# Two attention stages, then a routed expert feed-forward with layer norms

A Trainium2 kernel in raw Bass, and a series of changes to it. Each change is traced through the code, then its result is given.

The kernel handles 16 pairs of sequences, 512 tokens each, in one hardware loop that every engine walks with the same list of steps: stage A (attention with rotary positions), stage B (causal attention) and stage M (top-two expert routing and the expert layers). The sync engine moves data, the tensor engine does transposes and matmuls into two small PSUM slots (`d_ps`) and two large ones (`a_ps`), the vector engine drains `d_ps`, the scalar engine drains `a_ps`, and Pool does elementwise SBUF arithmetic and the causal masking of `pt`. Queries and keys are split into high and low fp16 parts and packed by DMA into `qp` and `kz`; row maxima enter the score matmul as extra rows. Order comes from hand-placed semaphores: those in `counted` start at 1, except `summed` at 2 and `pv_done` at 4, and `t(per, k)` gives the threshold i * per + k + 1 for pair i. The rings `d_full`/`d_free` and `a_full`/`a_free` count PSUM slots across all stages.

## The inputs

The reference program's inputs, by name, type and shape:

~~~text
L0_attn_x: float32 [32, 256, 128]
L0_attn_qkv_w: float32 [384, 128]
L0_attn_qkv_b: float32 [384]
L0_attn_proj_w: float32 [128, 128]
L0_attn_proj_b: float32 [128]
L0_ffn_ln1_w: float32 [128]
L0_ffn_c_attn_w: float32 [128, 384]
L0_ffn_c_proj_w: float32 [128, 128]
L0_ffn_ln2_w: float32 [128]
L0_ffn_router_w: float32 [128, 8]
L0_ffn_w1: float32 [128, 2048]
L0_ffn_w2: float32 [2048, 128]
~~~

## The kernel

This version passes the check below.

~~~python
import numpy as np
import concourse.bass as bass
from concourse import mybir
from contextlib import ExitStack
C = 128
SEQ, T = 32, 256
H, HD = 16, 8
E, F = 8, 256
P = 128
QUADS, J = 4, 4
PAIR = 2 * T
PAIRS = SEQ * T // PAIR
TILES = PAIR // P
NF = E * F // P
DATA = 3 * 32
ROWS = DATA + H
MSCALE = 64.0
MASKED = 60000.0
DIAG = 1024.0
EPS = 1e-5
SCALE = HD ** -0.5
class Ring:
    def __init__(self, slots, base):
        self.slots, self.base, self.used = slots, base, 0
    def next(self):
        i = self.used
        self.used += 1
        return i % self.slots, self.base + (i + 1)
class Turn:
    def __init__(self, i, off):
        self.i, self.off = i, off
    def __call__(self, per, k):
        return self.i * per + (self.off * per + k + 1)
    def raw(self, per, k):
        return self.i * per + (self.off * per + k)
    def index(self):
        return self.i + self.off if self.off else self.i
def stage_steps():
    def attention(s):
        steps = []
        def maxima(b):
            return [(s, "max", b, q) for q in range(QUADS)] + [(s, "mt", b)]
        def weights(b):
            out = []
            for u in range(8):
                out.append((s, "exp", b, u))
                if u >= 2:
                    out.append((s, "pv", b, u - 2))
                if u == 6:
                    out.append((s, "uev", b, 0))
            return out + [(s, "pv", b, 6), (s, "pv", b, 7), (s, "uev", b, 1), (s, "ut", b, 0), (s, "ut", b, 1)]
        steps += maxima(0)
        steps += merge([weights(0), maxima(1)])
        steps += weights(1)
        return steps + [(s, "ot"), (s, "proj")]
    a = [("A", "in"), ("A", "qkv"), ("A", "pack")] + attention("A") + [("A", "ln")]
    b = [("B", "ln"), ("B", "in"), ("B", "qkv"), ("B", "pack")] + attention("B")
    m = [("M", "ln"), ("M", "in"), ("M", "logits"), ("M", "route1"), ("M", "e2"), ("M", "route2")]
    m += [("M", "up", c) for c in range(NF // 2)]
    m += [("M", "down", t, g) for t in range(TILES) for g in range(2)]
    m += [("M", "out")]
    return {"A": a, "B": b, "M": m}
def merge(lists):
    keyed = []
    for n, steps in enumerate(lists):
        keyed += [((k + 0.5) / len(steps), n, k, s) for k, s in enumerate(steps)]
    return [x[3] for x in sorted(keyed, key=lambda x: x[:3])]
D_UNITS = {"A": 46, "B": 36, "M": 10}
PACKS = 16 * (3 + 3 * J)
A_UNITS = {"A": 16, "B": 16, "M": 8}
def sections():
    stages = stage_steps()
    out = []
    for lo, hi, offs in SECTIONS:
        lists = [stages[s] for s in "MBA" if s in offs]
        out.append((lo, hi, offs, interleave(lists)))
    return out
SECTIONS = [(0, PAIRS, {"A": 0, "B": 0, "M": 0})]
def interleave(lists):
    return [x for l in lists[::-1] for x in l]
def program(nc, x, w_a, b_cols, bv_row, proj_a, pb_row, ln1, w_b, proj_b, ln2, router, w1, w2,
            ident, rope, mask, ones_rows, out):
    f32, f16 = mybir.dt.float32, mybir.dt.float16
    ALU, ACT, AX = mybir.AluOpType, mybir.ActivationFunctionType, mybir.AxisListType
    x_v = x.rearrange("(n t p) c -> n p t c", t=TILES, p=P)
    out_v = out.rearrange("(n t p) c -> n p t c", t=TILES, p=P)
    ctx = ExitStack()
    with ctx:
        def sb(name, shape, dt=f32):
            return ctx.enter_context(nc.sbuf_tensor(name, shape, dt))
        def sem(name):
            return ctx.enter_context(nc.semaphore(name))
        hid = sb("hid", [P, NF, PAIR])
        wa_f = hid[:, 0:2, :].rearrange("p a n -> p (a n)")[:, 0:5 * C].rearrange("p (g c) -> p g c", g=5)
        wb_f = hid[:, 2, 0:3 * C].rearrange("p (g c) -> p g c", g=3)
        rt_f = hid[:, 3, 0:E]
        w1_f = hid[:, 4:4 + E * F // PAIR, :].rearrange("p a n -> p (a n)")
        wa = sb("wa", [P, 2, 5, C], f16)
        wb = sb("wb", [P, 2, 3, C], f16)
        w1s = sb("w1s", [P, 2, E * F], f16)
        w2s = sb("w2s", [P, NF, C])
        rts = sb("rts", [P, 2, E], f16)
        projs = {"A": sb("proj_as", [P, C]), "B": sb("proj_bs", [P, C])}
        bcol = sb("bcol", [P, 4])
        bv = sb("bv", [P, C])
        pb = sb("pb", [P, C])
        lnw = {"B": sb("ln1s", [P, 1]), "M": sb("ln2s", [P, 1])}
        idf = sb("idf", [P, P])
        big = sb("big", [P, P], f16)
        ropes = sb("ropes", [P, 2, T])
        masks = sb("masks", [P, P], f16)
        epsc = sb("epsc", [P, TILES])
        halfc = sb("halfc", [P, TILES])
        order = sb("order", [P, TILES, E])
        L = {}
        for s in "AB":
            L[s] = dict(
                xs=sb(f"xs{s}", [P, 2, PAIR], f16),
                qs=sb(f"qs{s}", [P, 2, 2, PAIR], f16),
                qp=sb(f"qp{s}", [P, QUADS, PAIR], f16),
                kz=sb(f"kz{s}", [P, QUADS, J, PAIR], f16),
                v=sb(f"v{s}", [P, TILES, H, 32]),
                mx=sb(f"mx{s}", [P, 2, 2, H]),
                mt=sb(f"mt{s}", [H, 2, T], f16),
                pt=sb(f"pt{s}", [P, 4, J, T]),
                u=sb(f"u{s}", [P, QUADS, T]),
                rec=sb(f"rec{s}", [P, 2, H]),
                o=sb(f"o{s}", [P, TILES, C]),
                scratch=nc.dram_tensor(f"scratch{s}", [2, 2, P, PAIR], f16, kind="Internal").ap(),
            )
            L[s]["ot"] = L[s]["o"][:, :, :].rearrange("p t c -> p (t c)")
        xin = sb("xin", [P, TILES, C])
        xpb = sb("xpb", [P, TILES, C])
        rot = sb("rot", [P, 4, PAIR])
        ya = sb("ya", [P, TILES, C])
        x1 = sb("x1", [P, TILES, C])
        zb = sb("zb", [P, TILES, C])
        x2 = sb("x2", [P, TILES, C])
        x12 = sb("x12", [P, TILES, C])
        zm = sb("zm", [P, TILES, C])
        xsm = sb("xsm", [P, 2, PAIR], f16)
        tmp = sb("tmp", [P, 2, 4, C])
        part = sb("part", [P, 2, C])
        half = sb("half", [P, C])
        acc = sb("acc", [P, TILES, C])
        yout = zm
        stats = {k: sb(f"stats{k}", [P, TILES, 6]) for k in ("a", "b", "m", "o")}
        mv = {k: sb(f"mv{k}", [P, TILES, 2]) for k in ("a", "b", "m", "o")}
        ve = {k: sb(f"ve{k}", [P, TILES]) for k in ("a", "b", "m", "o")}
        rstd = {k: sb(f"rstd{k}", [P, TILES]) for k in ("a", "b", "m", "o")}
        lg = sb("lg", [P, TILES, E])
        best = sb("best", [P, 2, TILES])
        eq = sb("eq", [P, TILES, E])
        turn_ = sb("turn_", [P, TILES])
        sel = sb("sel", [P, 2, TILES, E])
        rest = sb("rest", [P, TILES, E])
        diff = sb("diff", [P, TILES])
        ed = sb("ed", [P, TILES])
        den = sb("den", [P, TILES])
        wts = sb("wts", [P, 2, TILES])
        gsel = sb("gsel", [P, 2, TILES, E])
        gate = sb("gate", [P, TILES, E])
        d_ps = [ctx.enter_context(nc.psum_tensor(f"d_ps{i}", [P, 512], f32)) for i in range(2)]
        a_ps = [ctx.enter_context(nc.psum_tensor(f"a_ps{i}", [P, 1024], f32)) for i in range(2)]
        u_ps = {s: ctx.enter_context(nc.psum_tensor(f"u_ps{s}", [P, 2, T], f32)) for s in "AB"}
        loaded = sem("loaded")
        rows_set = sem("rows_set")
        wait_carried = sem("wait_carried")
        consts = sem("consts")
        zeroed = sem("zeroed")
        split_w = sem("split_w")
        d_full, d_free = sem("d_full"), sem("d_free")
        a_full, a_free = sem("a_full"), sem("a_free")
        counted = []
        def csem(name):
            counted.append(sem(name))
            return counted[-1]
        x_loaded = csem("x_loaded")
        xpb_done = csem("xpb_done")
        rot_done = csem("rot_done")
        out_stored = csem("out_stored")
        out_done = csem("out_done")
        x1_done, x2_done = csem("x1_done"), csem("x2_done")
        S = {}
        for s in "AB":
            S[s] = {k: csem(f"{k}_{s}") for k in (
                "xs_done",
                "split_done",
                "stored",
                "packed",
                "v_done",
                "mx_done",
                "mt_done",
                "exp_done",
                "pv_done",
                "u_done",
                "o_done",
                "ot_done",
            )}
            S[s]["mrows"] = [csem(f"mrows{b}_{s}") for b in range(2)]
        x12_done = csem("x12_done")
        masked = csem("masked")
        z_done = {s: csem(f"z_done{s}") for s in "BM"}
        stats_done = {k: csem(f"stats_done_{k}") for k in ("a", "b", "m", "o")}
        rstd_done = {k: csem(f"rstd_done_{k}") for k in ("a", "b", "m", "o")}
        xsm_done = csem("xsm_done")
        diff_done, ed_done, gate_done = csem("diff_done"), csem("ed_done"), csem("gate_done")
        hid_done = csem("hid_done")
        gated = csem("gated")
        summed = csem("summed")
        dve_link = {s: sem(f"dve_link_{s}") for s in "ABM"}
        pool_link = {s: sem(f"pool_link_{s}") for s in "ABM"}
        DVE_LINKS = {"A": 7, "B": 9, "M": 19}
        POOL_LINKS = {"A": 5, "B": 1, "M": 18}
        N_LOADS = 15
        plan = sections()
        class Now:
            def __init__(self, i, lo, offs, base, links=None):
                self.turn = {s: Turn(i, o) for s, o in offs.items()}
                nd = sum(D_UNITS[s] for s in offs)
                na = sum(A_UNITS[s] for s in offs)
                if isinstance(i, int):
                    self.d, self.a = Ring(2, base[0]), Ring(2, base[1])
                else:
                    self.d, self.a = Ring(2, i * nd + (base[0] - lo * nd)), Ring(2, i * na + (base[1] - lo * na))
                self.per, self.k = links, {s: 0 for s in offs}
            def link(self, s):
                self.k[s] += 1
                return self.turn[s].raw(self.per[s], self.k[s])
            def end(self):
                for s, k in self.k.items():
                    assert self.per is None or k == self.per[s], (s, k, self.per[s])
        def walk(eng, do, links=None):
            base = [0, 0]
            for lo, hi, offs, steps in plan:
                def turn(i):
                    now = Now(i, lo, offs, tuple(base), links)
                    for step in steps:
                        do(now, *step)
                    now.end()
                if hi - lo == 1:
                    turn(lo)
                else:
                    with eng.Fori(lo, hi) as i:
                        turn(i)
                base[0] += (hi - lo) * sum(D_UNITS[s] for s in offs)
                base[1] += (hi - lo) * sum(A_UNITS[s] for s in offs)
        block = ctx.enter_context(nc.Block())
        @block.sync
        def _(sp):
            for dst, src in ((wa_f, w_a), (bcol[:, :], b_cols), (wb_f, w_b),
                             (idf[:, :], ident), (ropes[:, :, :], rope), (bv[:, :], bv_row.partition_broadcast(P)),
                             (pb[:, :], pb_row.partition_broadcast(P)), (projs["A"][:, :], proj_a),
                             (masks[:, :], mask), (lnw["B"][:, :], ln1), (projs["B"][:, :], proj_b),
                             (lnw["M"][:, :], ln2), (rt_f, router), (w1_f, w1),
                             (w2s[:, :, :], w2)):
                sp.dma_start(dst, src).then_inc(loaded, 16)
            sp.wait_ge(zeroed, 2)
            for s in "AB":
                sp.dma_start(L[s]["kz"][DATA:ROWS, :, :, :], ones_rows).then_inc(rows_set, 16)
            def do(now, s, step, *args):
                t = now.turn[s]
                if (s, step) == ("A", "in"):
                    sp.wait_ge(S["A"]["xs_done"], t(1, 0))
                    sp.wait_ge(xpb_done, t(1, 0))
                    sp.dma_start(xin[:, :, :], x_v[t.index(), :, :, :]).then_inc(x_loaded, 16)
                if step == "pack":
                    B, Z = L[s], S[s]
                    sp.wait_ge(Z["packed"], t(PACKS, 0))
                    for w in range(2):
                        sp.wait_ge(Z["split_done"], t(2, w + 1))
                        sp.dma_start(B["scratch"][w].rearrange("h p n -> p h n"), B["qs"][:, w, :, :]).then_inc(Z["stored"], 16)
                    sp.wait_ge(Z["pv_done"], t(16, 3))
                    sp.wait_ge(Z["stored"], t(32, 32))
                    q_src, k_src = B["scratch"][0], B["scratch"][1]
                    for c, h in ((0, 0), (1, 0), (2, 1)):
                        sp.dma_start(B["qp"][32 * c:32 * c + 32, :, :],
                                     q_src[h].rearrange("(q r) n -> r q n", q=QUADS)).then_inc(Z["packed"], 16)
                    for c, h in ((0, 0), (1, 1), (2, 0)):
                        for j in range(J):
                            r = 32 * c + HD * j
                            sp.dma_start(B["kz"][r:r + HD, :, j, :],
                                         k_src[h].rearrange("(q j d) n -> j d q n", q=QUADS, j=J)[j]).then_inc(Z["packed"], 16)
                if step == "mt":
                    b, = args
                    sp.wait_ge(S[s]["mt_done"], t(2, b + 1))
                    for q in range(QUADS):
                        sp.dma_start(L[s]["qp"][DATA:ROWS, q, b * T:(b + 1) * T], L[s]["mt"][:, b, :]).then_inc(S[s]["mrows"][b], 16)
                if step == "out":
                    sp.wait_ge(out_done, t(1, 1))
                    sp.dma_start(out_v[t.index(), :, :, :], yout[:, :, :]).then_inc(out_stored, 16)
            for q in counted[0::4]:
                sp.sem_inc(q, 1)
            walk(sp, do)
            sp.wait_ge(out_stored, 1 + 16 * PAIRS)
        @block.gpsimd
        def _(pool):
            for q in counted[1::4]:
                pool.sem_inc(q, 1)
            pool.sem_inc(summed, 1)
            for s in "AB":
                pool.sem_inc(S[s]["pv_done"], 3)
            pool.memset(epsc[:, :], EPS).then_inc(consts, 1)
            pool.memset(halfc[:, :], -0.5).then_inc(consts, 1)
            for e in range(E):
                pool.memset(order[:, :, e:e + 1], float(E - e))
            pool.memset(L["A"]["v"][:, :, :, :], 0.0).then_inc(consts, 1)
            pool.memset(L["B"]["v"][:, :, :, :], 0.0).then_inc(consts, 1)
            pool.wait_ge(consts, 4)
            for s in "AB":
                pool.memset(L[s]["v"][:, :, :, HD:HD + 1], 1.0).then_inc(consts, 1)
            pool.wait_ge(loaded, 16 * N_LOADS)
            pool.tensor_scalar(big[:, :], idf[:, :], DIAG, 0.0, ALU.mult, ALU.add).then_inc(consts, 1)
            def do(now, s, step, *args):
                t = now.turn[s]
                def rsqrt(k, per_pair_credit=True):
                    pool.wait_ge(stats_done[k], t(1, 1))
                    pool.tensor_tensor(ve[k][:, :], mv[k][:, :, 1], epsc[:, :], ALU.add).then_inc(pool_link[s], 1)
                    pool.wait_ge(pool_link[s], now.link(s))
                    pool.tensor_tensor(rstd[k][:, :], ve[k][:, :], halfc[:, :], ALU.pow).then_inc(rstd_done[k], 1)
                if (s, step) == ("A", "in"):
                    pool.wait_ge(x_loaded, t(16, 16))
                    pool.wait_ge(x1_done, t(1, 0))
                    pool.tensor_tensor(xpb[:, :, :], xin[:, :, :], pb[:, :].unsqueeze(1).to_broadcast([P, TILES, C]), ALU.add).then_inc(xpb_done, 1)
                if (s, step) == ("A", "qkv"):
                    for w in range(2):
                        pool.wait_ge(rot_done, t(4, 2 * w + 2))
                        pool.wait_ge(S["A"]["stored"], t(32, 0))
                        pool.tensor_tensor(L["A"]["qs"][:, w, 0, :], rot[:, 2 * w, :], rot[:, 2 * w + 1, :], ALU.add).then_inc(pool_link["A"], 1)
                        pool.wait_ge(pool_link["A"], now.link("A"))
                        pool.tensor_tensor(rot[:, 2 * w, :], rot[:, 2 * w, :], rot[:, 2 * w + 1, :], ALU.add).then_inc(pool_link["A"], 1)
                        pool.wait_ge(pool_link["A"], now.link("A"))
                        pool.tensor_tensor(L["A"]["qs"][:, w, 1, :], rot[:, 2 * w, :], L["A"]["qs"][:, w, 0, :], ALU.subtract).then_inc(S["A"]["split_done"], 1)
                if (s, step) == ("A", "ln"):
                    rsqrt("a")
                if (s, step) == ("B", "ln"):
                    rsqrt("b")
                if (s, step) == ("M", "ln"):
                    rsqrt("m")
                if (s, step) == ("M", "out"):
                    rsqrt("o")
                if (s, step) == ("B", "proj"):
                    pool.wait_ge(x2_done, t(1, 1))
                    pool.tensor_tensor(x12[:, :, :], x2[:, :, :], x1[:, :, :], ALU.add).then_inc(x12_done, 1)
                if (s, step) == ("B", "exp"):
                    b, u = args
                    kt = u % 2
                    pool.wait_ge(S["B"]["exp_done"], t(16, 8 * b + u + 1))
                    pool.sem_inc(wait_carried, 1)
                    v = L["B"]["pt"][:, u % 4, :, kt * P:(kt + 1) * P]
                    pool.affine_select(out=v, in_=v, pattern=[[0, J], [1, P]], compare_op=ALU.is_ge, fill=0.0,
                                       base=0, channel_multiplier=-1).then_inc(masked, 1)
                if (s, step) == ("M", "down"):
                    tile, g = args
                    n = 2 * tile + g
                    pool.wait_ge(gated, t(8, n + 1))
                    if n == 0:
                        pool.wait_ge(out_done, t(1, 0))
                        pool.wait_ge(x12_done, t(1, 1))
                    tm = tmp[:, n % 2]
                    pool.tensor_tensor(part[:, :, :], tm[:, 0:2, :], tm[:, 2:4, :], ALU.add).then_inc(pool_link["M"], 1)
                    pool.wait_ge(pool_link["M"], now.link("M"))
                    pool.tensor_tensor(half[:, :], part[:, 0, :], part[:, 1, :], ALU.add).then_inc(pool_link["M"], 1)
                    pool.wait_ge(pool_link["M"], now.link("M"))
                    pool.tensor_tensor(acc[:, tile, :], half[:, :], x12[:, tile, :] if g == 0 else acc[:, tile, :], ALU.add).then_inc(summed, 1)
                    pool.wait_ge(summed, t(8, n + 2))
            walk(pool, do, {"A": POOL_LINKS["A"], "B": POOL_LINKS["B"], "M": POOL_LINKS["M"]})
        @block.scalar
        def _(act):
            for q in counted[2::4]:
                act.sem_inc(q, 1)
            act.sem_inc(a_free, 2)
            def do(now, s, step, *args):
                t = now.turn[s]
                if step == "exp":
                    b, u = args
                    B, Z = L[s], S[s]
                    slot, count = now.a.next()
                    n = 8 * b + u
                    act.wait_ge(a_full, count)
                    act.wait_ge(Z["pv_done"], t(16, n))
                    if s == "B" and u % 2:
                        dst, src = B["pt"][:, u % 4, :, P:T], a_ps[slot][:, 0:J * P].rearrange("p (j n) -> p j n", j=J)
                    else:
                        dst, src = B["pt"][:, u % 4, :, :], a_ps[slot][:, :].rearrange("p (j n) -> p j n", j=J)
                    act.activation(dst, src, ACT.Exp, scale=SCALE).then_inc(Z["exp_done"], 1)
                    act.wait_ge(Z["exp_done"], t(16, n + 1))
                    act.sem_inc(a_free, 1)
                if step == "uev":
                    b, half_ = args
                    B, Z = L[s], S[s]
                    act.wait_ge(Z["pv_done"], t(16, 8 * b + 4 * half_ + 4 + 3))
                    act.wait_ge(Z["o_done"], t(4, 2 * b))
                    act.activation(B["u"][:, 2 * half_:2 * half_ + 2, :], u_ps[s][:, :, :], ACT.Copy).then_inc(Z["u_done"], 1)
                if step == "e2":
                    act.wait_ge(diff_done, t(1, 1))
                    act.wait_ge(gate_done, t(1, 0))
                    act.activation(ed[:, :], diff[:, :], ACT.Exp).then_inc(ed_done, 1)
                if step == "up":
                    c, = args
                    slot, count = now.a.next()
                    act.wait_ge(a_full, count)
                    if c == 0:
                        act.wait_ge(gated, t(8, 0))
                    act.activation(hid[:, 2 * c:2 * c + 2, :], a_ps[slot][:, :].rearrange("p (c n) -> p c n", c=2), ACT.Gelu).then_inc(hid_done, 1)
                    act.wait_ge(hid_done, t(8, c + 1))
                    act.sem_inc(a_free, 1)
            walk(act, do)
        @block.tensor
        def _(pe):
            for q in counted[3::4]:
                pe.sem_inc(q, 1)
            pe.wait_ge(loaded, 16 * N_LOADS)
            pe.wait_ge(rows_set, 32)
            pe.wait_ge(consts, 7)
            pe.wait_ge(split_w, 8)
            def three(dst, wide, moving):
                for n, (a, b) in enumerate(((0, 0), (1, 0), (0, 1))):
                    last = pe.matmul(dst, wide(a), moving(b), start=n == 0, stop=n == 2)
                return last
            def turned(now, src):
                slot, count = now.d.next()
                pe.wait_ge(d_free, count)
                for i in range(TILES):
                    last = pe.transpose(d_ps[slot][:, i * P:(i + 1) * P], src[:, i, :], idf[:, :])
                last.then_inc(d_full, 1)
            def do(now, s, step, *args):
                t = now.turn[s]
                if step == "in":
                    if s == "A":
                        pe.wait_ge(x_loaded, t(16, 16))
                        turned(now, xin)
                    else:
                        pe.wait_ge(z_done[s], t(1, 1))
                        turned(now, zb if s == "B" else zm)
                if step == "qkv":
                    xs, w = L[s]["xs"], wa if s == "A" else wb
                    pe.wait_ge(S[s]["xs_done"], t(1, 1))
                    n_t = 4 if s == "A" else 2
                    for g in range(n_t):
                        slot, count = now.d.next()
                        pe.wait_ge(d_free, count)
                        three(d_ps[slot][:, :], lambda a: w[:, a, g, :], lambda b: xs[:, b, :]).then_inc(d_full, 1)
                    slot, count = now.d.next()
                    pe.wait_ge(d_free, count)
                    for i in range(TILES):
                        last = three(d_ps[slot][:, i * P:(i + 1) * P], lambda a: xs[:, a, i * P:(i + 1) * P],
                                     lambda b: w[:, b, n_t, :])
                    last.then_inc(d_full, 1)
                if step == "max":
                    b, q = args
                    B = L[s]
                    if b == 0 and q == 0:
                        pe.wait_ge(S[s]["packed"], t(PACKS, PACKS))
                    for qt in range(2):
                        at = b * T + qt * P
                        wide = B["qp"][0:DATA, q, at:at + P]
                        if s == "B" and qt == 0:
                            slot, count = now.d.next()
                            pe.wait_ge(d_free, count)
                            pe.matmul(d_ps[slot][:, :], wide, B["kz"][0:DATA, q, :, b * T:b * T + P], start=True, stop=False)
                            pe.matmul(d_ps[slot][:, :], big[:, :], masks[:, :].unsqueeze(1).to_broadcast([P, J, P]),
                                      start=False, stop=True).then_inc(d_full, 1)
                            continue
                        for h in range(2):
                            slot, count = now.d.next()
                            pe.wait_ge(d_free, count)
                            last = pe.matmul(d_ps[slot][:, :], wide, B["kz"][0:DATA, q, 2 * h:2 * h + 2, b * T:(b + 1) * T],
                                             start=True, stop=s == "A")
                            if s == "B":
                                last = pe.matmul(d_ps[slot][:, :].rearrange("p (j n) -> p j n", j=2)[:, :, P:T], big[:, :],
                                                 masks[:, :].unsqueeze(1).to_broadcast([P, 2, P]), start=False, stop=True)
                            last.then_inc(d_full, 1)
                if step == "mt":
                    b, = args
                    pe.wait_ge(S[s]["mx_done"], t(2, b + 1))
                    slot, count = now.d.next()
                    pe.wait_ge(d_free, count)
                    for qt in range(2):
                        last = pe.transpose(d_ps[slot][0:H, qt * P:(qt + 1) * P], L[s]["mx"][:, b, qt, :], idf[:, :])
                    last.then_inc(d_full, 1)
                if step == "exp":
                    b, u = args
                    B = L[s]
                    q, kt = u // 2, u % 2
                    if u == 0:
                        pe.wait_ge(S[s]["mrows"][b], t(64, 64))
                    slot, count = now.a.next()
                    pe.wait_ge(a_free, count)
                    first = P if s == "B" and kt else 0
                    n = T - first
                    for j in range(J):
                        last = pe.matmul(a_ps[slot][:, j * n:(j + 1) * n], B["kz"][0:ROWS, q, j, b * T + kt * P:b * T + (kt + 1) * P],
                                         B["qp"][0:ROWS, q, b * T + first:(b + 1) * T], start=True, stop=True)
                    last.then_inc(a_full, 1)
                if step == "pv":
                    b, u = args
                    B, Z = L[s], S[s]
                    q, kt = u // 2, u % 2
                    if b == 0 and u == 0:
                        pe.wait_ge(Z["v_done"], t(1, 1))
                    pe.wait_ge(masked if s == "B" else Z["exp_done"], t(16, 8 * b + u + 1))
                    if u % 4 == 0:
                        pe.wait_ge(Z["u_done"], t(4, 2 * b + u // 4))
                    first = P if s == "B" and kt else 0
                    for j in range(J):
                        last = pe.matmul(u_ps[s][32 * j:32 * j + 32, q % 2, first:T], B["v"][:, 2 * b + kt, J * q + j, :],
                                         B["pt"][:, u % 4, j, first:T], start=kt == 0, stop=kt == 1)
                    last.then_inc(Z["pv_done"], 1)
                if step == "ut":
                    b, qt = args
                    pe.wait_ge(S[s]["u_done"], t(4, 2 * b + 2))
                    slot, count = now.d.next()
                    pe.wait_ge(d_free, count)
                    for q in range(QUADS):
                        last = pe.transpose(d_ps[slot][:, q * P:(q + 1) * P], L[s]["u"][:, q, qt * P:(qt + 1) * P], idf[:, :])
                    last.then_inc(d_full, 1)
                if step == "ot":
                    pe.wait_ge(S[s]["o_done"], t(4, 4))
                    turned(now, L[s]["o"])
                if step == "proj":
                    pe.wait_ge(S[s]["ot_done"], t(1, 1))
                    slot, count = now.d.next()
                    pe.wait_ge(d_free, count)
                    for i in range(TILES):
                        last = pe.matmul(d_ps[slot][:, i * P:(i + 1) * P], L[s]["ot"][:, i * P:(i + 1) * P], projs[s][:, :],
                                         start=True, stop=True)
                    last.then_inc(d_full, 1)
                if step == "logits":
                    pe.wait_ge(xsm_done, t(1, 1))
                    slot, count = now.d.next()
                    pe.wait_ge(d_free, count)
                    for i in range(TILES):
                        last = three(d_ps[slot][:, i * E:(i + 1) * E], lambda a: xsm[:, a, i * P:(i + 1) * P], lambda b: rts[:, b, :])
                    last.then_inc(d_full, 1)
                if step == "up":
                    c, = args
                    slot, count = now.a.next()
                    pe.wait_ge(a_free, count)
                    for k in range(2):
                        f = 2 * c + k
                        last = three(a_ps[slot][:, k * PAIR:(k + 1) * PAIR], lambda a: w1s[:, a, f * P:(f + 1) * P], lambda b: xsm[:, b, :])
                    last.then_inc(a_full, 1)
                if step == "down":
                    tile, g = args
                    if g == 0:
                        pe.wait_ge(hid_done, t(8, 8))
                    slot, count = now.d.next()
                    pe.wait_ge(d_free, count)
                    for e in range(4):
                        for k in range(2):
                            f = 2 * (4 * g + e) + k
                            last = pe.matmul(d_ps[slot][:, e * C:(e + 1) * C], hid[:, f, tile * P:(tile + 1) * P], w2s[:, f, :],
                                             start=k == 0, stop=k == 1)
                    last.then_inc(d_full, 1)
            walk(pe, do)
        @block.vector
        def _(dve):
            dve.sem_inc(d_free, 2)
            for s in "AB":
                dve.memset(L[s]["kz"][:, :, :, :], 0.0).then_inc(zeroed, 1)
            dve.wait_ge(loaded, 16 * N_LOADS)
            k = 0
            for f, hl in ((wa_f, lambda h: wa[:, h, :, :]), (wb_f, lambda h: wb[:, h, :, :]),
                          (w1_f, lambda h: w1s[:, h, :]), (rt_f, lambda h: rts[:, h, :])):
                dve.tensor_copy(hl(0), f).then_inc(split_w, 1)
                k += 1
                dve.wait_ge(split_w, k)
                dve.tensor_tensor(hl(1), f, hl(0), ALU.subtract).then_inc(split_w, 1)
                k += 1
            dve.wait_ge(consts, 7)
            def ring(now):
                slot, count = now.d.next()
                dve.wait_ge(d_full, count)
                return d_ps[slot]
            def do(now, s, step, *args):
                t = now.turn[s]
                link = dve_link[s]
                def stats_of(k, src):
                    for i in range(TILES):
                        last = dve.bn_stats(stats[k][:, i, :], src[:, i, :])
                    last.then_inc(link, 1)
                    dve.wait_ge(link, now.link(s))
                    dve.sem_inc(wait_carried, 1)
                    for i in range(TILES):
                        last = dve.bn_aggr(mv[k][:, i, :], stats[k][:, i, :])
                    last.then_inc(stats_done[k], 1)
                def normalised(k, dst, src, done):
                    dve.wait_ge(rstd_done[k], t(1, 1))
                    for i in range(TILES):
                        last = dve.tensor_scalar(dst[:, i, :], src[:, i, :], mv[k][:, i, 0:1], rstd[k][:, i:i + 1], ALU.subtract, ALU.mult)
                    last.then_inc(done, 1)
                if step == "in":
                    xs = xsm if s == "M" else L[s]["xs"]
                    if s == "M":
                        dve.wait_ge(hid_done, t(8, 0))
                    ps = ring(now)
                    if s == "A":
                        dve.tensor_copy(xs[:, 0, :], ps[:, :]).then_inc(link, 1)
                        dve.wait_ge(link, now.link(s))
                        dve.tensor_tensor(xs[:, 1, :], ps[:, :], xs[:, 0, :], ALU.subtract).then_inc(S["A"]["xs_done"], 1)
                        dve.wait_ge(S["A"]["xs_done"], t(1, 1))
                    else:
                        dve.tensor_scalar(xs[:, 0, :], ps[:, :], lnw[s][:, 0:1], None, ALU.mult).then_inc(link, 1)
                        dve.wait_ge(link, now.link(s))
                        done = xsm_done if s == "M" else S[s]["xs_done"]
                        dve.scalar_tensor_tensor(xs[:, 1, :], ps[:, :], lnw[s][:, 0:1], xs[:, 0, :], ALU.mult, ALU.subtract).then_inc(done, 1)
                        dve.wait_ge(done, t(1, 1))
                    dve.sem_inc(d_free, 1)
                if (s, step) == ("A", "qkv"):
                    dve.wait_ge(S["A"]["split_done"], t(2, 0))
                    for g in range(4):
                        ps = ring(now)
                        dve.scalar_tensor_tensor(rot[:, g, :].rearrange("p (b n) -> p b n", b=2), ps[:, :].rearrange("p (b n) -> p b n", b=2),
                                                 bcol[:, g:g + 1], ropes[:, g % 2, :].unsqueeze(1).to_broadcast([P, 2, T]),
                                                 ALU.add, ALU.mult).then_inc(rot_done, 1)
                        dve.wait_ge(rot_done, t(4, g + 1))
                        dve.sem_inc(d_free, 1)
                if (s, step) == ("B", "qkv"):
                    dve.wait_ge(S["B"]["stored"], t(32, 0))
                    for g in range(2):
                        ps = ring(now)
                        qs = L["B"]["qs"]
                        dve.tensor_copy(qs[:, g, 0, :], ps[:, :]).then_inc(link, 1)
                        dve.wait_ge(link, now.link(s))
                        dve.tensor_tensor(qs[:, g, 1, :], ps[:, :], qs[:, g, 0, :], ALU.subtract).then_inc(S["B"]["split_done"], 1)
                        dve.wait_ge(S["B"]["split_done"], t(2, g + 1))
                        dve.sem_inc(d_free, 1)
                if step == "qkv":
                    dve.wait_ge(S[s]["pv_done"], t(16, 3))
                    ps = ring(now)
                    v = L[s]["v"]
                    for i in range(TILES):
                        src = ps[:, i * P:(i + 1) * P].rearrange("p (h d) -> p h d", d=HD)
                        if s == "A":
                            last = dve.tensor_tensor(v[:, i, :, 0:HD], src, bv[:, :].rearrange("p (h d) -> p h d", d=HD), ALU.add)
                        else:
                            last = dve.tensor_copy(v[:, i, :, 0:HD], src)
                    last.then_inc(S[s]["v_done"], 1)
                    dve.wait_ge(S[s]["v_done"], t(1, 1))
                    dve.sem_inc(d_free, 1)
                if step == "max":
                    b, q = args
                    mx = L[s]["mx"]
                    for qt in range(2):
                        if s == "B" and qt == 0:
                            ps = ring(now)
                            dve.tensor_reduce(mx[:, b, 0, J * q:J * q + J], ps[:, :].rearrange("p (j n) -> p j n", j=J), AX.X, ALU.max).then_inc(d_free, 1)
                            continue
                        for h in range(2):
                            ps = ring(now)
                            at = J * q + 2 * h
                            dve.tensor_reduce(mx[:, b, qt, at:at + 2], ps[:, :].rearrange("p (j n) -> p j n", j=2), AX.X, ALU.max).then_inc(d_free, 1)
                    if q == QUADS - 1:
                        dve.wait_ge(d_free, now.d.base + (now.d.used + 2))
                        dve.sem_inc(S[s]["mx_done"], 1)
                if step == "mt":
                    b, = args
                    for bb in range(2):
                        dve.wait_ge(S[s]["mrows"][bb], t(64, 0))
                    ps = ring(now)
                    dve.tensor_scalar(L[s]["mt"][:, b, :], ps[0:H, 0:T], -1.0 / MSCALE, None, ALU.mult).then_inc(S[s]["mt_done"], 1)
                    dve.wait_ge(S[s]["mt_done"], t(2, b + 1))
                    dve.sem_inc(d_free, 1)
                if step == "ut":
                    b, qt = args
                    B = L[s]
                    ps = ring(now)
                    v = ps[:, :].rearrange("p (h r) -> p h r", r=32)
                    dve.reciprocal(B["rec"][:, qt, :], v[:, :, HD]).then_inc(link, 1)
                    dve.wait_ge(link, now.link(s))
                    dve.tensor_tensor(B["o"][:, 2 * b + qt, :].rearrange("p (h d) -> p h d", d=HD), v[:, :, 0:HD],
                                      B["rec"][:, qt, :].unsqueeze(2).to_broadcast([P, H, HD]), ALU.mult).then_inc(S[s]["o_done"], 1)
                    dve.wait_ge(S[s]["o_done"], t(4, 2 * b + qt + 1))
                    dve.sem_inc(d_free, 1)
                if step == "ot":
                    ps = ring(now)
                    dve.tensor_copy(L[s]["ot"], ps[:, :]).then_inc(S[s]["ot_done"], 1)
                    dve.wait_ge(S[s]["ot_done"], t(1, 1))
                    dve.sem_inc(d_free, 1)
                if step == "proj":
                    if s == "A":
                        dve.wait_ge(xpb_done, t(1, 1))
                        dst, res = ya, xpb
                    else:
                        dve.wait_ge(x12_done, t(1, 0))
                        dst, res = x2, x1
                    ps = ring(now)
                    dve.tensor_tensor(dst[:, :, :], ps[:, :].rearrange("p (t c) -> p t c", t=TILES), res[:, :, :], ALU.add).then_inc(link, 1)
                    dve.wait_ge(link, now.link(s))
                    dve.sem_inc(d_free, 1)
                    if s == "B":
                        dve.sem_inc(x2_done, 1)
                if (s, step) == ("A", "ln"):
                    stats_of("a", ya)
                    dve.wait_ge(x12_done, t(1, 0))
                    normalised("a", x1, ya, x1_done)
                    dve.wait_ge(x1_done, t(1, 1))
                if (s, step) == ("B", "ln"):
                    stats_of("b", x1)
                    normalised("b", zb, x1, z_done["B"])
                if (s, step) == ("M", "ln"):
                    stats_of("m", x2)
                    dve.wait_ge(out_stored, t(16, 0))
                    normalised("m", zm, x2, z_done["M"])
                if step == "logits":
                    ps = ring(now)
                    dve.tensor_copy(lg[:, :, :], ps[:, 0:TILES * E].rearrange("p (t e) -> p t e", e=E)).then_inc(link, 1)
                    dve.wait_ge(link, now.link(s))
                    dve.sem_inc(d_free, 1)
                def wide(ap):
                    return ap.unsqueeze(2).to_broadcast([P, TILES, E])
                def choose(n, src):
                    dve.tensor_reduce(best[:, n, :], src, AX.X, ALU.max).then_inc(link, 1)
                    dve.wait_ge(link, now.link(s))
                    dve.tensor_tensor(eq[:, :, :], src, wide(best[:, n, :]), ALU.is_ge).then_inc(link, 1)
                    dve.wait_ge(link, now.link(s))
                    dve.tensor_tensor(eq[:, :, :], eq[:, :, :], order[:, :, :], ALU.mult).then_inc(link, 1)
                    dve.wait_ge(link, now.link(s))
                    dve.tensor_reduce(turn_[:, :], eq[:, :, :], AX.X, ALU.max).then_inc(link, 1)
                    dve.wait_ge(link, now.link(s))
                    dve.tensor_tensor(sel[:, n, :, :], eq[:, :, :], wide(turn_[:, :]), ALU.is_equal).then_inc(link, 1)
                    dve.wait_ge(link, now.link(s))
                if step == "route1":
                    choose(0, lg[:, :, :])
                    dve.scalar_tensor_tensor(rest[:, :, :], sel[:, 0, :, :], -3.0e38, lg[:, :, :], ALU.mult, ALU.add).then_inc(link, 1)
                    dve.wait_ge(link, now.link(s))
                    choose(1, rest[:, :, :])
                    dve.tensor_tensor(diff[:, :], best[:, 1, :], best[:, 0, :], ALU.subtract).then_inc(diff_done, 1)
                if step == "route2":
                    dve.wait_ge(ed_done, t(1, 1))
                    dve.tensor_scalar(den[:, :], ed[:, :], 1.0, None, ALU.add).then_inc(link, 1)
                    dve.wait_ge(link, now.link(s))
                    dve.reciprocal(wts[:, 0, :], den[:, :]).then_inc(link, 1)
                    dve.wait_ge(link, now.link(s))
                    dve.tensor_tensor(wts[:, 1, :], wts[:, 0, :], ed[:, :], ALU.mult).then_inc(link, 1)
                    dve.wait_ge(link, now.link(s))
                    for n in range(2):
                        last = dve.tensor_tensor(gsel[:, n, :, :], sel[:, n, :, :], wide(wts[:, n, :]), ALU.mult)
                    last.then_inc(link, 1)
                    dve.wait_ge(link, now.link(s))
                    dve.tensor_tensor(gate[:, :, :], gsel[:, 0, :, :], gsel[:, 1, :, :], ALU.add).then_inc(gate_done, 1)
                    dve.wait_ge(gate_done, t(1, 1))
                if step == "down":
                    tile, g = args
                    n = 2 * tile + g
                    dve.wait_ge(summed, t(8, n))
                    ps = ring(now)
                    dve.tensor_tensor(tmp[:, n % 2], ps[:, :].rearrange("p (e c) -> p e c", e=4),
                                      gate[:, tile, 4 * g:4 * g + 4].unsqueeze(2).to_broadcast([P, 4, C]), ALU.mult).then_inc(gated, 1)
                    dve.wait_ge(gated, t(8, n + 1))
                    dve.sem_inc(d_free, 1)
                if (s, step) == ("M", "out"):
                    dve.wait_ge(summed, t(8, 8 + 1))
                    stats_of("o", acc)
                    normalised("o", yout, acc, out_done)
            walk(dve, do, DVE_LINKS)
_INS = ["x", "w_a", "b_cols", "bv_row", "proj_a", "pb_row", "ln1", "w_b", "proj_b", "ln2", "router", "w1", "w2",
        "ident", "rope", "mask", "ones_rows"]
def constants():
    pos = np.arange(T, dtype=np.float32)
    inv = (1.0 / np.float32(10000.0) ** (np.arange(0, HD, 2, dtype=np.float32) / np.float32(HD))).astype(np.float32)
    freqs = pos[None, :] * inv[:, None]
    cos, sin = np.cos(freqs), np.sin(freqs)
    d = np.arange(P) % HD
    sign = np.where(d % 2 == 0, -1.0, 1.0)[:, None].astype(np.float32)
    rope = np.stack([cos[d // 2], sin[d // 2] * sign], axis=1).astype(np.float32)
    q, k = np.arange(P)[:, None], np.arange(P)[None, :]
    mask = np.where(k > q, -MASKED, 0.0).astype(np.float16)
    rows = np.zeros((H, QUADS, J, PAIR), np.float16)
    for h in range(H):
        rows[h, h // J, h % J, :] = MSCALE
    return {"ident": np.eye(P, dtype=np.float32), "rope": rope, "mask": mask, "ones_rows": rows}
def kernel(L0_attn_x, L0_attn_qkv_w, L0_attn_qkv_b, L0_attn_proj_w, L0_attn_proj_b, L0_ffn_ln1_w,
           L0_ffn_c_attn_w, L0_ffn_c_proj_w, L0_ffn_ln2_w, L0_ffn_router_w, L0_ffn_w1, L0_ffn_w2):
    import concourse.bacc as bacc
    from concourse.bass_utils import run_bass_kernel_spmd
    swapped = np.arange(C) ^ 1
    w = np.asarray(L0_attn_qkv_w).reshape(3, C, C)
    bias = np.asarray(L0_attn_qkv_b).reshape(3, C)
    arrays = {
        "x": np.asarray(L0_attn_x).reshape(SEQ * T, C),
        "w_a": np.stack([w[0].T, w[0][swapped].T, w[1].T, w[1][swapped].T, w[2].T], axis=1),
        "b_cols": np.stack([bias[0], bias[0][swapped], bias[1], bias[1][swapped]], axis=1),
        "bv_row": bias[2],
        "proj_a": np.asarray(L0_attn_proj_w).T,
        "pb_row": np.asarray(L0_attn_proj_b),
        "ln1": np.asarray(L0_ffn_ln1_w).reshape(C, 1),
        "w_b": np.asarray(L0_ffn_c_attn_w).reshape(C, 3, C),
        "proj_b": np.asarray(L0_ffn_c_proj_w),
        "ln2": np.asarray(L0_ffn_ln2_w).reshape(C, 1),
        "router": np.asarray(L0_ffn_router_w),
        "w1": np.asarray(L0_ffn_w1),
        "w2": np.asarray(L0_ffn_w2).reshape(NF, P, C).transpose(1, 0, 2),
        **constants(),
    }
    arrays = {k: np.ascontiguousarray(v) for k, v in arrays.items()}
    nc = bacc.Bacc("TRN2", target_bir_lowering=False, num_devices=1)
    args = [nc.dram_tensor(f"in_{k}", arrays[k].shape, mybir.dt.from_np(arrays[k].dtype), kind="ExternalInput").ap() for k in _INS]
    out = nc.dram_tensor("out_0", (SEQ * T, C), mybir.dt.float32, kind="ExternalOutput").ap()
    program(nc, *args, out)
    r = run_bass_kernel_spmd(nc, [{f"in_{k}": arrays[k] for k in _INS}], core_ids=[0])
    return r.results[0]["out_0"].reshape(SEQ, T, C)
~~~

## The check

Each version is built for the chip and then run in the instruction-level simulator with its race detector on. The run must end, and the outputs must be finite and agree with the reference within bounds. A version can fail by a data race (a PSUM bank conflict among them), a semaphore race, a deadlock, NaN or inf, wrong values, a read of memory that it has not written, or a refusal by the build. The simulator fills memory that was never written with NaN and refuses most reads of bytes that still belong to an earlier tile.

## Change 1, to the kernel above

This one passes the check and is taken as given; some later changes start from it.

~~~diff
--- before.py
+++ after.py
@@ -165,7 +165,6 @@
         u_ps = {s: ctx.enter_context(nc.psum_tensor(f"u_ps{s}", [P, 2, T], f32)) for s in "AB"}
         loaded = sem("loaded")
         rows_set = sem("rows_set")
-        wait_carried = sem("wait_carried")
         consts = sem("consts")
         zeroed = sem("zeroed")
         split_w = sem("split_w")
@@ -346,7 +345,6 @@
                     b, u = args
                     kt = u % 2
                     pool.wait_ge(S["B"]["exp_done"], t(16, 8 * b + u + 1))
-                    pool.sem_inc(wait_carried, 1)
                     v = L["B"]["pt"][:, u % 4, :, kt * P:(kt + 1) * P]
                     pool.affine_select(out=v, in_=v, pattern=[[0, J], [1, P]], compare_op=ALU.is_ge, fill=0.0,
                                        base=0, channel_multiplier=-1).then_inc(masked, 1)
@@ -581,7 +579,7 @@
                         last = dve.bn_stats(stats[k][:, i, :], src[:, i, :])
                     last.then_inc(link, 1)
                     dve.wait_ge(link, now.link(s))
-                    dve.sem_inc(wait_carried, 1)
+                    dve.wait_ge(consts, 7)
                     for i in range(TILES):
                         last = dve.bn_aggr(mv[k][:, i, :], stats[k][:, i, :])
                     last.then_inc(stats_done[k], 1)
~~~

## Change 2, on top of change 1

~~~diff
--- before.py
+++ after.py
@@ -681,7 +681,7 @@
                         dve.wait_ge(xpb_done, t(1, 1))
                         dst, res = ya, xpb
                     else:
-                        dve.wait_ge(x12_done, t(1, 0))
+                        dve.wait_ge(summed, t(8, 1))
                         dst, res = x2, x1
                     ps = ring(now)
                     dve.tensor_tensor(dst[:, :, :], ps[:, :].rearrange("p (t c) -> p t c", t=TILES), res[:, :, :], ALU.add).then_inc(link, 1)
@@ -691,7 +691,6 @@
                         dve.sem_inc(x2_done, 1)
                 if (s, step) == ("A", "ln"):
                     stats_of("a", ya)
-                    dve.wait_ge(x12_done, t(1, 0))
                     normalised("a", x1, ya, x1_done)
                     dve.wait_ge(x1_done, t(1, 1))
                 if (s, step) == ("B", "ln"):
@@ -699,7 +698,6 @@
                     normalised("b", zb, x1, z_done["B"])
                 if (s, step) == ("M", "ln"):
                     stats_of("m", x2)
-                    dve.wait_ge(out_stored, t(16, 0))
                     normalised("m", zm, x2, z_done["M"])
                 if step == "logits":
                     ps = ring(now)
@@ -751,6 +749,7 @@
                 if (s, step) == ("M", "out"):
                     dve.wait_ge(summed, t(8, 8 + 1))
                     stats_of("o", acc)
+                    dve.wait_ge(out_stored, t(16, 0))
                     normalised("o", yout, acc, out_done)
             walk(dve, do, DVE_LINKS)
 _INS = ["x", "w_a", "b_cols", "bv_row", "proj_a", "pb_row", "ln1", "w_b", "proj_b", "ln2", "router", "w1", "w2",
~~~

The change makes stage B's `proj` wait on `summed` instead of `x12_done`, drops the `x12_done` wait before `x1` is written, and moves the `out_stored` wait from M's `ln` to M's `out`. Two things are to be checked: whether the store from `yout` has finished reading before `normalised` rewrites `zm`, and whether Pool has read `x1` and `x2` for `x12` before the next pair overwrites them.

`yout = zm`, so in pair i `normalised("m", zm, x2, z_done["M"])` now comes before the `out_stored` wait. The sync engine issues the store of pair i-1 and then the load of `xin` for pair i. Both have 128 partitions outermost, so each uses all 16 DMA engines. The Trainium skill's page "DMA: Bandwidth & Descriptors" states that on one engine's queue a later descriptor's completion means an earlier one has finished reading. `pe.wait_ge(x_loaded, t(16, 16))` needs all 16 increments of the load; the transposes behind it raise the `d_full` for which the vector engine's A `in` waits. M's `ln` follows that, so the store has read `yout`.

`summed` starts at 2 and gains 8 a pair. Within a pair Pool raises it only behind `pool.wait_ge(x12_done, t(1, 1))`, so after the `x12` add has completed. B's `t(8, 1)` is 8i + 2, all eight of pair i-1, so `x2` is free. For `x1`, the vector engine passed `dve.wait_ge(summed, t(8, 8 + 1))`, the same 8i + 2, in pair i-1's `out`, before it reaches A's `ln`.

Verdict: it passes the check.

Result: the version passed the check.

## Change 3, to the kernel above

~~~diff
--- before.py
+++ after.py
@@ -683,7 +683,7 @@
                         dve.wait_ge(xpb_done, t(1, 1))
                         dst, res = ya, xpb
                     else:
-                        dve.wait_ge(x12_done, t(1, 0))
+                        dve.wait_ge(summed, t(8, 1))
                         dst, res = x2, x1
                     ps = ring(now)
                     dve.tensor_tensor(dst[:, :, :], ps[:, :].rearrange("p (t c) -> p t c", t=TILES), res[:, :, :], ALU.add).then_inc(link, 1)
@@ -693,7 +693,6 @@
                         dve.sem_inc(x2_done, 1)
                 if (s, step) == ("A", "ln"):
                     stats_of("a", ya)
-                    dve.wait_ge(x12_done, t(1, 0))
                     normalised("a", x1, ya, x1_done)
                     dve.wait_ge(x1_done, t(1, 1))
                 if (s, step) == ("B", "ln"):
~~~

The change makes stage B's `proj` wait on `summed` at `t(8, 1)` instead of `x12_done`, and removes the `x12_done` wait before stage A's `ln` writes `x1`. Two things are to be checked: whether `summed` at that threshold implies that Pool has finished reading the previous pair's `x2`, and whether Pool's addition into `x12` has read `x1` before `normalised` overwrites it.

`summed` starts at 2: one from `counted`, one from `pool.sem_inc(summed, 1)`. Each of the eight `down` steps adds 1, so 8i + 2 stands once pairs 0 to i-1 are complete. B's threshold `t(8, 1)` is 8i + 2. Pool reads `x2` in the addition that writes `x12` and raises `x12_done`, and the first `down` step of a pair waits with `pool.wait_ge(x12_done, t(1, 1))` before it can lead to any `summed` increment. All eight increments of pair i-1 thus follow the completed addition, and Pool has read the old `x2` when `proj` writes the new one. In pair 0 the wait asks for 2 and is met.

The same addition reads `x1`. In pair i-1 the vector engine's M `out` passes `dve.wait_ge(summed, t(8, 8 + 1))`, that is 8(i-1) + 10 = 8i + 2, again behind Pool's `x12_done` wait. A's `ln` of pair i comes later on the same vector queue, so `normalised("a", x1, ya, x1_done)` writes `x1` only after Pool's reads of it have ended.

Verdict: it passes the check.

Result: the version passed the check.

## Change 4, on top of change 1

~~~diff
--- before.py
+++ after.py
@@ -143,7 +143,7 @@
         part = sb("part", [P, 2, C])
         half = sb("half", [P, C])
         acc = sb("acc", [P, TILES, C])
-        yout = zm
+        yout = sb("yout", [P, TILES, C])
         stats = {k: sb(f"stats{k}", [P, TILES, 6]) for k in ("a", "b", "m", "o")}
         mv = {k: sb(f"mv{k}", [P, TILES, 2]) for k in ("a", "b", "m", "o")}
         ve = {k: sb(f"ve{k}", [P, TILES]) for k in ("a", "b", "m", "o")}
@@ -699,7 +699,6 @@
                     normalised("b", zb, x1, z_done["B"])
                 if (s, step) == ("M", "ln"):
                     stats_of("m", x2)
-                    dve.wait_ge(out_stored, t(16, 0))
                     normalised("m", zm, x2, z_done["M"])
                 if step == "logits":
                     ps = ring(now)
@@ -751,6 +750,7 @@
                 if (s, step) == ("M", "out"):
                     dve.wait_ge(summed, t(8, 8 + 1))
                     stats_of("o", acc)
+                    dve.wait_ge(out_stored, t(16, 0))
                     normalised("o", yout, acc, out_done)
             walk(dve, do, DVE_LINKS)
 _INS = ["x", "w_a", "b_cols", "bv_row", "proj_a", "pb_row", "ln1", "w_b", "proj_b", "ln2", "router", "w1", "w2",
~~~

The change gives `yout` its own SBUF buffer instead of sharing `zm`, and moves the `out_stored` wait from M's `ln` to just before `normalised` writes `yout`. Two things are to be checked: whether the tensor engine's transposes have finished reading `zm` before the next pair's `normalised` rewrites it, and whether the previous pair's store has finished reading `yout` before it is rewritten.

The four transposes of `zm` in M's `in` end in a `d_full` increment, and the vector engine waits for it in `ring` before it writes `xsm`; matmuls complete in order, so the next pair's `normalised` finds `zm` read. `out_stored` starts at 1 and gains 16 a pair, and `t(16, 0)` is 16i + 1, so the earlier stores have finished when `yout` is rewritten. Both places are ordered.

The new buffer must also fit. Per partition, the tiles from `hid` to `order` take 58,584 bytes, the two sets in `L` take 58,752 each, and `xin` to `acc` take 34,304: together 210,392. `yout` adds 4 * 128 * 4 = 2,048, giving 212,440. The Trainium skill's page "SBUF — State Buffer" gives 224 KiB less 16 KiB of DMA-descriptor scratch, which is about 212,800, so at most about 400 bytes remain. The tiles from `stats` to `gate` need 1,792 even without padding. Allocation runs out in that group, which the `stats` line opens directly after `yout`, and the kernel cannot be built.

Verdict: the build refuses it.

Result: the version was refused by the build.

~~~text
AssertionError: ran out of SBUF while allocating tensor statso (dt.float32[128, 4, 6]); need 96B, have 0B (base=229344, top=229344)
  line 799, in kernel: program(nc, *args, out)
  line 147, in program: stats = {k: sb(f"stats{k}", [P, TILES, 6]) for k in ("a", "b", "m", "o")}
  line 90, in sb: return ctx.enter_context(nc.sbuf_tensor(name, shape, dt))
~~~

## Change 5, to the kernel above

~~~diff
--- before.py
+++ after.py
@@ -346,7 +346,6 @@
                     b, u = args
                     kt = u % 2
                     pool.wait_ge(S["B"]["exp_done"], t(16, 8 * b + u + 1))
-                    pool.sem_inc(wait_carried, 1)
                     v = L["B"]["pt"][:, u % 4, :, kt * P:(kt + 1) * P]
                     pool.affine_select(out=v, in_=v, pattern=[[0, J], [1, P]], compare_op=ALU.is_ge, fill=0.0,
                                        base=0, channel_multiplier=-1).then_inc(masked, 1)
@@ -356,7 +355,6 @@
                     pool.wait_ge(gated, t(8, n + 1))
                     if n == 0:
                         pool.wait_ge(out_done, t(1, 0))
-                        pool.wait_ge(x12_done, t(1, 1))
                     tm = tmp[:, n % 2]
                     pool.tensor_tensor(part[:, :, :], tm[:, 0:2, :], tm[:, 2:4, :], ALU.add).then_inc(pool_link["M"], 1)
                     pool.wait_ge(pool_link["M"], now.link("M"))
~~~

The change removes Pool's `wait_carried` increment before `affine_select` and Pool's `x12_done` wait at the first `down` step. Two things are to be checked: whether `affine_select`, placed directly behind its `exp_done` wait, is held until `pt` is written, and whether Pool's addition into `x12` is ordered before the addition into `acc` that reads it.

Each unit's `act.activation(dst, src, ACT.Exp, scale=SCALE)` adds 1 to `exp_done` on completion; the semaphore starts at 1 and gains 16 a pair. Pool's threshold `t(16, 8 * b + u + 1)` is 16i + 8b + u + 2, which that unit's activation itself supplies. `affine_select` now directly follows this wait and works on a half of `pt` that the activation wrote, so it starts on finished data.

Pool itself writes `x12` in B's `proj` and reads it in the `acc` addition of `down`, both elementwise over 128 partitions. The Trainium skill's page "GPSIMD Engine Reference" says core k serves partitions 16k to 16k+15 of every instruction and starts the next one after finishing its share. Here each core reads the `x12` rows it wrote. Between the two stand the additions into `part` and `half`, each followed by `pool.wait_ge(pool_link["M"], now.link("M"))`, and they complete only when all eight cores have passed their share of `x12`. The addition into `acc` therefore reads the new sums.

Verdict: it passes the check.

Result: the version passed the check.

## Change 6, to the kernel above

~~~diff
--- before.py
+++ after.py
@@ -701,7 +701,6 @@
                     normalised("b", zb, x1, z_done["B"])
                 if (s, step) == ("M", "ln"):
                     stats_of("m", x2)
-                    dve.wait_ge(out_stored, t(16, 0))
                     normalised("m", zm, x2, z_done["M"])
                 if step == "logits":
                     ps = ring(now)
~~~

The change removes the vector engine's `out_stored` wait between `stats_of` and `normalised` in M's `ln`, leaving `yout` as another name for `zm`. Two things are to be checked: whether the previous pair's store has finished reading `yout` before `normalised` writes `zm`, and whether the transposes of `zm` have finished before M's `out` writes `yout`.

`zm` in pair i is written by the vector engine in M's `ln`; the store of pair i-1 reads the same bytes as `yout`. On the sync queue that store is followed by `sp.dma_start(xin[:, :, :], x_v[t.index(), :, :, :])` of pair i. Both transfers have 128 partitions as the slowest dimension, so both run on all 16 DMA engines, and on one engine's queue a later descriptor's completion guarantees that earlier ones have finished reading. `pe.wait_ge(x_loaded, t(16, 16))` asks for 16i + 17, all 16 engines' increments. The transposes of `xin` behind it raise `d_full` to 92i + 1, for which the vector engine waits in A's `in`, long before M's `ln`. The store has finished reading when `zm` is rewritten.

The transposes of `zm` fill the 83rd `d_ps` slot of the pair, after 46 for A and 36 for B. Their last one raises `d_full`, matmuls complete in program order, and the vector engine waits for 92i + 83 in M's `in`. `normalised("o", yout, acc, out_done)` comes later on that queue, so it overwrites bytes already read.

Verdict: it passes the check.

Result: the version passed the check.
